# A change to a kernel

A Trainium2 kernel in raw Bass. Each change is traced through the code before it is run; then its result is given, and at the end why.

## The inputs

From the reference program:

~~~python
kernel_name = 'mk_perceiver_d2_seqx_r4_91a6d5'
~~~

The reference program's inputs, by name, type and shape:

~~~text
x: float32 [32, 64, 256]
ctx_1024: float32 [32, 1601, 256]
L0_xattn_W: float32 [256, 512]
L0_xattn_b: float32 [256]
L0_attn_Wq: float32 [256, 256]
L0_attn_bq: float32 [256]
L0_attn_Wk: float32 [256, 256]
L0_attn_bk: float32 [256]
L0_attn_Wv: float32 [256, 256]
L0_attn_bv: float32 [256]
L0_attn_Wo: float32 [256, 256]
L0_attn_bo: float32 [256]
L0_attn_slopes: float32 [16]
L0_ffn_w_gate: float32 [8, 256]
L0_ffn_w1: float32 [8, 256, 128]
L0_ffn_w2: float32 [8, 128, 256]
L0_ffn_w3: float32 [8, 256, 128]
L0_ffn_sw1: float32 [256, 256]
L0_ffn_sw2: float32 [256, 256]
L0_ffn_sw3: float32 [256, 256]
L0_ffn_expert_bias: float32 [8]
L1_xattn_Wq: float32 [256, 256]
L1_xattn_bq: float32 [256]
L1_xattn_Wk: float32 [256, 256]
L1_xattn_bk: float32 [256]
L1_xattn_Wv: float32 [256, 256]
L1_xattn_bv: float32 [256]
L1_xattn_Wo: float32 [256, 256]
L1_xattn_bo: float32 [256]
L1_attn_dw_w: float32 [256, 1, 4]
L1_attn_dw_b: float32 [256]
L1_attn_pw_w: float32 [256, 256]
L1_attn_pw_b: float32 [256]
L1_attn_conv_gamma: float32 [256]
L1_attn_gru_gamma: float32 [256]
L1_attn_ff_gamma: float32 [256]
L1_attn_w_hg: float32 [4, 64, 192]
L1_attn_w_out: float32 [4, 96, 64]
L1_attn_w_gate: float32 [256, 682]
L1_attn_w_value: float32 [256, 682]
L1_attn_w_ff_out: float32 [682, 256]
L1_ffn_w1: float32 [1024, 256]
L1_ffn_w2: float32 [256, 1024]
~~~

## The kernel

This version passes the check below. Parts that the changes do not touch are left out, as marked.

~~~python
from contextlib import ExitStack
import concourse.bass as bass
from concourse import mybir
F32 = mybir.dt.float32
BF16 = mybir.dt.bfloat16
ACT = mybir.ActivationFunctionType
ALU = mybir.AluOpType
AX = mybir.AxisListType
P = 128
B, S, D = 32, 64, 256
KEYS = 1601
H, HD = 16, 16
C = D // P
NT = B * S // P
G = 4
NG = NT // G
GT = G * P
LN_EPS = 1e-5
KT = (KEYS + P - 1) // P
KF = KEYS // P
# ... lines 21 to 24 left out
E, EH = 8, 128
# ... lines 26 to 33 left out
class Chain:
    def __init__(self, eng, sem, base=0):
        self.eng, self.sem, self.base, self.n = eng, sem, base, 0
    def __call__(self, ins):
        self.n += 1
        ins.then_inc(self.sem, 1)
    def wait(self, met=None):
        if met:
            hold(self.eng, self.sem, self.base + self.n, met)
        else:
            self.eng.wait_ge(self.sem, self.base + self.n)
def hold(eng, sem, value, passed):
    eng.wait_ge(sem, value)
    eng.sem_inc(passed)
class Space:
    def __init__(self, nc, ctx, tag):
        self.nc, self.ctx, self.tag = nc, ctx, tag
    def sem(self, name):
        return self.ctx.enter_context(self.nc.semaphore(f"{self.tag}_{name}"))
    def sb(self, name, shape, dt=F32):
        return self.ctx.enter_context(self.nc.sbuf_tensor(f"{self.tag}_{name}", shape, dt))
    def ps(self, name, shape, dt=F32):
        return self.ctx.enter_context(self.nc.psum_tensor(f"{self.tag}_{name}", shape, dt))
def phase_context_sums(nc, d, keep):
    with ExitStack() as ctx:
        sp = Space(nc, ctx, "p0")
        NB = 4
        buf = [sp.sb(f"ctx{n}", [P, KT, D]) for n in range(NB)]
# ... lines 62 to 65 left out
        c2 = sp.sb("c2", [B, D])
        sum_ps = sp.ps("sum_ps", [P, C, B])
        c2_ps = sp.ps("c2_ps", [B, D])
        landed = [sp.sem(f"ctx_landed{n}") for n in range(NB)]
        summed = [sp.sem(f"summed{n}") for n in range(NB)]
# ... lines 71 to 78 stand in the diff
                sync.dma_start(keep.x[:, :, :], d["x"].rearrange("(t p) f -> p t f", p=P)).then_inc(keep_in, 16)
                sync.dma_start(keep.ident[:, :], d["ident"]).then_inc(keep_in, 16)
                sync.dma_start(keep.mask[:, :], d["mask"]).then_inc(keep_in, 16)
                sync.dma_start(w2[:, :, :], d["l0w"][:, L0_W.index("xa_w2"), :, :]).then_inc(weights_in, 16)
                sync.dma_start(bias[:, :], d["xa_b"].partition_broadcast(B)).then_inc(weights_in, 16)
# ... lines 84 to 86 left out
                with sync.Fori(0, B // NB) as i:
                    for n in range(NB):
                        sync.wait_ge(reduced[n], i + 1)
                        src = d["ctx"][bass.ds(i * (NB * KEYS) + n * KEYS, KF * P), :]
                        sync.dma_start(buf[n][:, 0:KF, :], src.rearrange("(p t) f -> p t f", p=P)).then_inc(landed[n], 16)
                        tail = d["ctx"][bass.ds(i * (NB * KEYS) + n * KEYS + KF * P, KR), :]
                        sync.dma_start(buf[n][0:KR, KF, :], tail).then_inc(landed[n], 16)
                for buf_, src in keep.l0_loads:
                    sync.dma_start(buf_, src, allow_slow_non_contiguous=True).then_inc(keep.l0_in, 16)
                sync.wait_ge(c2_ready, 1)
                sync.dma_start(d["c2_scratch"], c2[:, :]).then_inc(c2_stored, 16)
# ... lines 98 to 105 stand in the diff
                for n in range(NB):
                    z = pool.memset(buf[n][:, KF, :], 0.0)
                pool.memset(keep.ones[:, :], 1.0)
                z = pool.memset(keep.neg_half[:, :], -0.5)
                z.then_inc(zeroed, 1)
            @block.tensor
            def _(pe):
                pe.wait_ge(zeroed, 1)
                with pe.Fori(0, B // NB) as i:
# ... lines 115 to 124 left out
                mm.then_inc(c2_mm, 1)
            @block.vector
            def _(dve):
                for n in (NB - 2, NB - 1):
                    dve.sem_inc(summed[n], 1)
                with dve.Fori(0, B // NB) as i:
                    for n in range(NB):
                        hold(dve, landed[n], i * 32 + 32, passed)
                        hold(dve, summed[(n - 2) % NB], i + 1, passed)
# ... lines 134 to 138 left out
                dve.wait_ge(c2_mm, 1)
                dve.wait_ge(weights_in, 32)
                dve.scalar_tensor_tensor(out=c2[:, :], in0=c2_ps[:, :], scalar=1.0 / KEYS, in1=bias[:, :],
                                         op0=ALU.mult, op1=ALU.add).then_inc(c2_ready, 1)
class LayerNorm:
    def __init__(self, sp, keep, per, met):
        self.met = met
        self.per, self.keep = per, keep
# ... lines 147 to 149 left out
        self.stats_ready, self.rstd_ready, self.norm_ready, self.turned, self.nT_ready, self.pool_eps = (
            sp.sem(n) for n in ("ln_stats_ready", "ln_rstd_ready", "ln_norm_ready", "ln_turned", "ln_nT_ready", "ln_eps"))
    def at(self, i, k):
        return i * self.per + (k + 1)
    def dve(self, dve, chain, i, k, x, out):
        for j in range(G):
            chain(dve.bn_stats(self.stats[:, j, :], x(j)))
        chain.wait(self.met)
        for j in range(G):
            last = dve.bn_aggr(self.mv[:, j, :], self.stats[:, j, :])
        last.then_inc(self.stats_ready, 1)
        dve.wait_ge(self.rstd_ready, self.at(i, k))
        for j in range(G):
            last = dve.tensor_scalar(out(j), x(j), self.mv[:, j, 0:1], self.rstd[:, j:j + 1], ALU.subtract, ALU.mult)
        last.then_inc(self.norm_ready, 1)
    def pool(self, pool, i, k):
        hold(pool, self.stats_ready, self.at(i, k), self.met)
        pool.tensor_scalar(self.rstd[:, :], self.mv[:, :, 1], LN_EPS, None, ALU.add).then_inc(self.pool_eps, 1)
        pool.wait_ge(self.pool_eps, self.at(i, k))
        pool.tensor_tensor(self.rstd[:, :], self.rstd[:, :], self.keep.neg_half[:, 0:G], ALU.pow)\
            .then_inc(self.rstd_ready, 1)
def phase_layer0(nc, d, keep):
    with ExitStack() as ctx:
        sp = Space(nc, ctx, "p1")
        W, wg, bq, bk, bv, bo, dist, slopes = keep.l0
# ... lines 175 to 177 left out
        nb = sp.sb("n", [P, G, D])
        nT = sp.sb("nT", [P, C, GT])
        bdq = sp.sb("bdq", [P, C, GT // S, 2, S])
        kT = sp.sb("kT", [P, C, GT])
        V = sp.sb("V", [P, G, D])
# ... lines 183 to 191 left out
        A = sp.ps("A", [P, 4, 512])
        Q = sp.ps("Q", [P, 4, 512])
        Y = A[:, 2:4, :]
        (prep_done, x_biased, y_ready, y_used, q_ready, k_ready, q_evac, k_evac, s_ready, s_used,
         shifted, exp_ready, p_ready, pt_turned, pt_ready, o_ready, o0_ready, oT_ready, hh_ready, th_ready,
         hT_ready, lg_ready, lg_used, dve_self, prep_self, first_kept) = (sp.sem(n) for n in (
             "prep_done", "x_biased", "y_ready", "y_used", "q_ready", "k_ready", "q_evac", "k_evac",
             "s_ready", "s_used", "shifted", "exp_ready", "p_ready", "pt_turned", "pt_ready", "o_ready", "o0_ready",
             "oT_ready", "hh_ready", "th_ready", "hT_ready", "lg_ready", "lg_used", "dve_self", "prep_self", "first_kept"))
        n_in = len(keep.l0_loads)
        met = keep.passed
        ln = LayerNorm(sp, keep, 3, met)
        def xt(i, j):
# ... lines 205 to 216 stand in the diff
                    ln.pool(pool, i, 1)
                    hold(pool, ln.norm_ready, ln.at(i, 1), met)
                    pool.tensor_tensor(group(keep.x, i), group(keep.x, i),
                                       bo[:, :].unsqueeze(1).to_broadcast([P, G, D]), ALU.add).then_inc(x_biased, 1)
# ... lines 221 to 230 stand in the diff
                    turn(0)
                    turn(1)
                    act.wait_ge(q_ready, i + 1)
                    for c in range(C):
                        for par in range(2):
                            last = act.activation(bdq[:, c, :, par, :], Q[:, c, :].rearrange("p (b q) -> p b q", q=S), ACT.Identity,
                                                  bias=bqm[:, c, par:par + 1], scale=keep.mask[:, 2 + par:3 + par])
                    last.then_inc(q_evac, 1)
                    for h in range(2):
                        act.wait_ge(shifted, 2 * i + h + 1)
                        act.activation(SA[h][:, :, :, :], SA[h][:, :, :, :], ACT.Exp).then_inc(exp_ready, 1)
                    for h in range(2):
                        act.wait_ge(pt_turned, 2 * i + h + 1)
                        act.activation(PT[:, 0, :, :].rearrange("p (c j) q -> p c (j q)", c=2), A[:, 0:2, :], ACT.Copy)\
                            .then_inc(pt_ready, 1)
                        act.wait_ge(o_ready, 2 * i + h + 1)
                        act.wait_ge(oT_ready, 2 * i + h + 1)
                        act.activation(O0[:, :, :, :].rearrange("p a g q -> p (a g) q"), Q[:, 2 * h:2 * h + 2, :].rearrange("p a (g e q) -> p (a g) e q", e=2, q=S)[:, :, 0, :],
                                       ACT.Copy, scale=keep.mask[:, 0:1]).then_inc(o0_ready, 1)
# ... lines 250 to 267 stand in the diff
                        for j in range(G):
                            for c in range(C):
                                mm = pe.matmul(Y[:, j // 2, (j % 2) * D:(j % 2 + 1) * D], src(c, j), w[:, c, :],
                                               start=(c == 0), stop=(c == C - 1))
                        mm.then_inc(y_ready, 1)
                    def columns(out, w):
                        for m in range(C):
                            for c in range(C):
                                mm = pe.matmul(out[:, m, :], w[:, c, m * P:(m + 1) * P], nT[:, c, :],
                                               start=(c == 0), stop=(c == C - 1))
# ... lines 278 to 284 stand in the diff
                    columns(Q[:, 0:2, :], W["wq"]).then_inc(q_ready, 1)
                    columns(Q[:, 2:4, :], W["wk"]).then_inc(k_ready, 1)
                    rows(tok, W["wv"], 1)
                    pe.wait_ge(q_evac, i + 1)
                    pe.wait_ge(k_evac, i + 1)
                    for h in range(2):
                        pe.wait_ge(s_used, 2 * i + h + 1)
                        for c in range(C):
                            for b in range(4):
                                for j in range(4):
                                    r, t0 = slice(32 * j, 32 * j + 32), (4 * h + b) * S
                                    mm = pe.matmul(Q[:, j, (4 * c + b) * S:(4 * c + b + 1) * S],
                                                   bdq[r, c, 4 * h + b, :, :].rearrange("p e q -> p (e q)"), kT[r, c, t0:t0 + S],
# ... lines 298 to 301 left out
                    for h in range(2):
                        pe.wait_ge(p_ready, 2 * i + h + 1)
                        for t in range(2):
                            for c in range(C):
                                for j in range(4):
                                    mm = pe.transpose(A[:, 2 * t + c, j * P:(j + 1) * P],
                                                      SA[h][:, j, 4 * c + 2 * t:4 * c + 2 * t + 2, :], keep.ident[:, :])
                        mm.then_inc(pt_turned, 1)
                        hold(pe, pt_ready, 4 * i + 2 * h + 2, met)
                        for t in range(2):
                            for c in range(C):
                                for e in range(2):
                                    for j in range(4):
                                        r = slice(S * e, S * e + S)
                                        mm = pe.matmul(Q[32 * j:32 * j + 32, 2 * h + e, (2 * t + c) * P:(2 * t + c + 1) * P],
# ... lines 317 to 321 left out
                    turn(2)
                    columns(Q[:, 0:2, :], W["sw1"])
                    columns(Q[:, 2:4, :], W["sw3"]).then_inc(hh_ready, 1)
                    for j in range(G):
                        for c in range(C):
                            mm = pe.matmul(A[:, 0, j * E:(j + 1) * E], tok(c, j), wg[:, c, :],
                                           start=(c == 0), stop=(c == C - 1))
                    mm.then_inc(lg_ready, 1)
# ... lines 330 to 339 stand in the diff
                    for par in range(2):
                        prep(dve.tensor_tensor(bqm[:, c, par:par + 1], bq[:, c:c + 1], keep.mask[:, 2 + par:3 + par], ALU.mult))
                prep(dve.tensor_tensor(alibi[:, :, :], dist[:, :].unsqueeze(1).to_broadcast([P, 8, S]),
                                       slopes[:, :].unsqueeze(2).to_broadcast([P, 8, S]), ALU.mult))
# ... lines 344 to 362 stand in the diff
                    dve.wait_ge(k_ready, i + 1)
                    for c in range(C):
                        last = dve.tensor_scalar(kT[:, c, :], Q[:, 2 + c, :], bk[:, c:c + 1], None, ALU.add)
                    last.then_inc(k_evac, 1)
                    dve.wait_ge(y_ready, 4 * i + 2)
                    dve.tensor_tensor(V[:, :, :], Y.rearrange("p a (b f) -> p (a b) f", b=2),
                                      bv[:, :].unsqueeze(1).to_broadcast([P, G, D]), ALU.add).then_inc(y_used, 1)
                    for h in range(2):
                        sa = SA[h][:, :, :, :].rearrange("p j g k -> p (j g) k")
                        dve.wait_ge(s_ready, 2 * i + h + 1)
                        for c in range(C):
                            ins = dve.tensor_tensor(
                                SA[h][:, :, 4 * c:4 * c + 4, :], Q[:, :, 4 * c * S:(4 * c + 4) * S].rearrange("p j (b k) -> p j b k", b=4),
                                alibi[:, 4 * c:4 * c + 4, :].unsqueeze(2).to_broadcast([P, 4, 4, S]), ALU.add)
                        ins.then_inc(s_used, 1)
# ... lines 378 to 391 left out
                    for h in range(2):
                        dve.wait_ge(pt_turned, 2 * i + h + 1)
                        dve.tensor_copy(PT[:, 1, :, :].rearrange("p (c j) q -> p c (j q)", c=2), A[:, 2:4, :])\
                            .then_inc(pt_ready, 1)
                        dve.wait_ge(o0_ready, 2 * i + h + 1)
                        for e in range(2):
                            ins = dve.scalar_tensor_tensor(
                                out=oT[:, h, :, e, :], in0=Q[:, 2 * h + e, :].rearrange("p (g a q) -> p g a q", a=2, q=S)[:, :, 1, :],
                                scalar=keep.mask[:, 1:2], in1=O0[:, e, :, :], op0=ALU.mult, op1=ALU.add)
                        ins.then_inc(oT_ready, 1)
# ... lines 402 to 407 stand in the diff
                    ch.wait()
                    dve.scalar_tensor_tensor(out=hT[:, :, :], in0=u[:, :, :], scalar=0.5, in1=Q[:, 2:4, :],
                                             op0=ALU.mult, op1=ALU.mult).then_inc(hT_ready, 1)
# ... lines 411 to 417 stand in the diff
        GE = E * E
        w13 = sp.sb("w13", [P, C, E, D])
        w2 = sp.sb("w2", [P, E, D])
        ebias = sp.sb("ebias", [P, E])
        pair = sp.sb("pair", [P, NT, 2])
# ... lines 423 to 454 left out
        (in_, shifted, exped, cnt_ready, tot_mm, first_mm, first_ready, tab_mm, tab_ready, table_in, onew_ready,
         one_ready, turned, oneT_ready, hh_ready, th_ready, hid_ready, sT_mm, sT_ready, out_mm, dve_self) = (
             sp.sem(n) for n in (
                 "in", "shifted", "exped", "cnt_ready", "tot_mm", "first_mm", "first_ready", "tab_mm", "tab_ready",
                 "table_in", "onew_ready", "one_ready", "turned", "oneT_ready", "hh_ready", "th_ready", "hid_ready",
                 "sT_mm", "sT_ready", "out_mm", "dve_self"))
        wsum_in, wsum_ready, wsum_mm = (sp.sem(n) for n in ("wsum_in", "wsum_ready", "wsum_mm"))
# ... lines 462 to 467 left out
        with nc.Block() as block:
# ... lines 469 to 495 left out
            def _(pe):
# ... lines 497 to 509 left out
                def turn(q):
                    if q >= 2:
                        pe.wait_ge(oneT_ready, q - 1)
                    for t in range(4):
                        mm = pe.transpose(X[q % 2][:, t, :], onew[:, 4 * q + t, :, :, :].rearrange("p s g e -> p (s g e)"),
                                          keep.ident[:, :])
                    mm.then_inc(turned, 1)
# ... lines 517 to 546 left out
            def _(dve):
# ... lines 548 to 598 left out
                for s in range(2):
                    last = dve.tensor_tensor(onew[:, :, s, :, :].rearrange("p t g e -> p t (g e)"),
# ... lines 601 to 603 left out
                def evac(q):
                    dve.wait_ge(turned, q + 1)
# ... lines 606 to 640 left out
def phase_queries(nc, d, keep):
    with ExitStack() as ctx:
        sp = Space(nc, ctx, "pq")
        wq, bq, bq4, bo = sp.sb("wq", [P, C, D]), sp.sb("bq", [P, C]), sp.sb("bq4", [P, C]), sp.sb("bo", [P, D])
        nb = sp.sb("n", [P, G, D])
        nT = sp.sb("nT", [P, C, GT])
        A, Q = sp.ps("A", [P, C, GT]), sp.ps("Q", [P, C, GT])
        passed = keep.passed
        in_, bias_ready, q_ready, q_evac, x_biased, dve_self = (sp.sem(n) for n in (
            "in", "bias_ready", "q_ready", "q_evac", "x_biased", "dve_self"))
        ln = LayerNorm(sp, keep, 1, passed)
        def xt(i, j):
            return keep.x.rearrange("p t f -> p (t f)")[:, bass.ds(i * (G * D) + j * D, D)]
        with nc.Block() as block:
# ... lines 655 to 668 left out
            def _(act):
                act.wait_ge(bias_ready, 1)
                with act.Fori(0, NG) as i:
                    act.wait_ge(ln.turned, ln.at(i, 0))
                    act.activation(nT[:, 0, :], A[:, 0, :], ACT.Copy).then_inc(ln.nT_ready, 1)
# ... lines 674 to 677 left out
                    last.then_inc(q_evac, 1)
            @block.tensor
            def _(pe):
                pe.wait_ge(in_, 48)
                with pe.Fori(0, NG) as i:
                    pe.wait_ge(ln.norm_ready, ln.at(i, 0))
# ... lines 684 to 686 left out
                    mm.then_inc(ln.turned, 1)
                    pe.wait_ge(ln.nT_ready, 2 * ln.at(i, 0))
                    pe.wait_ge(q_evac, i + 1)
# ... lines 690 to 694 left out
            def _(dve):
                dve.sem_inc(q_evac, 1)
                dve.wait_ge(in_, 48)
                dve.tensor_scalar(bq4[:, :], bq[:, :], HD ** -0.5, None, ALU.mult).then_inc(bias_ready, 1)
                PER = 4
                with dve.Fori(0, NG) as i:
                    ch = Chain(dve, dve_self, i * PER)
                    ln.dve(dve, ch, i, 0, lambda j: xt(i, j), lambda j: nb[:, j, :])
                    dve.wait_ge(ln.turned, ln.at(i, 0))
                    dve.tensor_copy(nT[:, 1, :], A[:, 1, :]).then_inc(ln.nT_ready, 1)
                    assert ch.n == PER
def phase_context_attention(nc, d, keep):
    with ExitStack() as ctx:
        sp = Space(nc, ctx, "p3")
# ... lines 709 to 713 left out
        NPR = 3
        W = {n: sp.sb(f"w_{n}", [P, C, D]) for n in ("wk", "wv", "wo")}
        bk, bv = sp.sb("bk", [P, C]), sp.sb("bv", [P, D])
# ... lines 717 to 724 left out
        V = [sp.sb(f"V{s}", [P, KT, D]) for s in range(2)]
# ... lines 726 to 740 left out
        O = sp.ps("O", [P, C, P])
        RY = sp.ps("RY", [P, 512])
        R, Y = RY[:, 0:C * S].rearrange("p (c q) -> p c q", c=C), RY[:, C * S:C * S + D]
        landed, turned, k1_ready, split, pool_self = (sp.sem(n) for n in (
            "rows_landed", "rows_turned", "k1_ready", "split", "pool_self"))
        stacked = [sp.sem(f"stacked{c}") for c in range(C)]
        passed = keep.passed
        (in_, cleared, m_filled, m_used, bd_ready, bd_free, s_filled, s_used, max_ready, exp_ready, t_filled, t_used,
         o_ready, o_used, spread_ready, r_ready, oT_ready, y_ready, y_used, dve_self) = (sp.sem(n) for n in (
# ... lines 750 to 753 left out
        NQ = len(KCH)
# ... lines 755 to 757 left out
        def turn(g):
            return [("turn", g, c) for c in range(C)]
# ... lines 760 to 772 left out
        def load(sync, batch):
            src = d["ctx"][bass.ds(batch * KEYS, KF * P), :]
            sync.dma_start(rows[:, 0:KF, :], src.rearrange("(p t) f -> p t f", p=P)).then_inc(landed, 16)
            sync.dma_start(rows[0:KR, KF, :], d["ctx"][bass.ds(batch * KEYS + KF * P, KR), :]).then_inc(landed, 16)
# ... lines 777 to 786 left out
        def fill(pe, f, s, batch):
# ... lines 788 to 790 left out
            if kind == "turn":
# ... lines 792 to 797 left out
                if f == LAST_TURN:
                    pe.wait_ge(m_filled, F + 1)
                    pe.sem_inc(turned, 1)
# ... lines 801 to 816 left out
        def drain(dve, f, s, batch):
# ... lines 818 to 820 left out
            if kind == "turn":
                n = (min(4 * a + 4, KT) - 4 * a) * P
                ins = dve.tensor_copy(rowsT[:, b, 4 * a * P:4 * a * P + n], bank[:, 0:n])
            elif kind == "key":
# ... lines 825 to 828 left out
                ins = dve.scalar_tensor_tensor(out=rest[a % 2][:, 0:kn], in0=bank[:, 0:kn], scalar=bk[:, b:b + 1],
                                               in1=parts[b][0][:, k0:k0 + kn], op0=ALU.add, op1=ALU.subtract)
            else:
                n = min(2 * a + 2, KT) - 2 * a
                ins = dve.tensor_tensor(V[s][:, 2 * a:2 * a + n, :], bank[:, 0:n * D].rearrange("p (t f) -> p t f", t=n),
                                        bv[:, :].unsqueeze(1).to_broadcast([P, n, D]), ALU.add)
            ins.then_inc(m_used, 1)
        def first_part(act, f, s, batch, earlier=True):
# ... lines 837 to 843 left out
            act.activation(parts[b][0][:, k0:k0 + kn], M[(s + f) % 2][:, 0:kn], ACT.Identity, bias=bk[:, b:b + 1]).then_inc(k1_ready, 1)
# ... lines 845 to 858 left out
        with nc.Block() as block:
            @block.sync
            def _(sync):
                for n in W:
                    sync.dma_start(W[n][:, :, :], d["l1w"][:, L1_W.index(n), :, :]).then_inc(in_, 16)
                sync.dma_start(bk[:, :], d["l1bk"]).then_inc(in_, 16)
# ... lines 865 to 869 left out
                sync.wait_ge(turned, 1)
# ... lines 871 to 873 left out
                def body(i, last):
                    for s in range(2):
                        if not last:
                            hold(sync, turned, 2 * i + s + 2, passed)
                            load(sync, 2 * i + s + 2)
                        if not (last and s == 1):
                            for c in range(C):
                                hold(sync, s_filled, NQ * (16 * i + 8 * s + UC * (c + 1)), passed)
                                stack_keys(sync, 2 * i + s + 1, c)
                pairs_of_batches(sync, body)
            @block.gpsimd
            def _(pool):
# ... lines 886 to 895 left out
                def queries(ch, i, s):
# ... lines 897 to 905 left out
                    for j in range(UC):
                        r = slice(32 * j, 32 * j + 32)
                        for k, slots in enumerate(((0, 0, 0, 1), (2, 1))):
                            for to, part in enumerate(slots):
                                ins = pool.tensor_tensor(qs[s][32 * to:32 * to + 32, k, :, j, :, :],
# ... lines 911 to 920 left out
                PER = 2 * (5 + C * NQ)
                def body(i, last):
                    ch = Chain(pool, pool_self, i * PER + start.n)
                    queries(ch, i, 1)
                    parts_of(ch, 2 * i + 1)
                    if not last:
                        queries(ch, i + 1, 0)
                        parts_of(ch, 2 * i + 2)
                        assert ch.n == PER, ch.n
                pairs_of_batches(pool, body)
            @block.tensor
            def _(pe):
# ... lines 933 to 971 left out
                def body(i, last):
# ... lines 973 to 1013 left out
            def _(act):
# ... lines 1015 to 1024 left out
                def turned_out(i, s, u, which=range(NQ)):
                    g = 16 * i + 8 * s + u
                    for n in which:
                        w = (min(4 * n + 4, KT) - 4 * n) * P
                        act.wait_ge(t_filled, NQ * g + n + 1)
                        act.activation(probT[u % UC][:, 4 * n * P:4 * n * P + w], T[n % 2][:, 0:w], ACT.Copy).then_inc(t_used, 1)
                def body(i, last):
                    for s in range(2):
                        def prepared(k, m):
                            for f in list(slot(k))[m]:
                                if not (last and s == 1):
                                    first_part(act, f, 1 - s, 2 * i + s + 1)
                        for u in range(U):
                            prepared(u, slice(0, 1))
                            if u:
                                turned_out(i, s, u - 1, range(NQ - 2))
                            prepared(u, slice(1, 2))
                            exps(i, s, u)
                            if u:
                                turned_out(i, s, u - 1, range(NQ - 2, NQ))
                            prepared(u, slice(2, None))
                        prepared(U, slice(0, 1))
                        turned_out(i, s, U - 1, range(NQ - 2))
                        prepared(U, slice(1, None))
                        turned_out(i, s, U - 1, range(NQ - 2, NQ))
                        prepared(U + 1, slice(None))
                pairs_of_batches(act, body)
            @block.vector
            def _(dve):
# ... lines 1054 to 1062 left out
                PER = 4
                def body(i, last):
                    ch = Chain(dve, dve_self, i * PER)
                    for s in range(2):
                        def prepared(k, m=slice(None)):
                            for f in list(slot(k))[m]:
                                if not (last and s == 1):
                                    drain(dve, f, 1 - s, 2 * i + s + 1)
                        for u in range(U):
                            g = 16 * i + 8 * s + u
                            for n, (k0, kn) in enumerate(KCH):
                                hold(dve, s_filled, NQ * g + n + 1, passed)
                                ins = dve.tensor_tensor_reduce(prob[u % NPR][:, k0:k0 + kn], Sc[n % 2][:, 0:kn], zeros[:, 0:kn], 1.0, -3.0e38,
                                                               ALU.add, ALU.max, mx[u % NPR][:, n:n + 1])
                                ins.then_inc(s_used, 1)
                            dve.wait_ge(s_used, NQ * (g + 1) + 2)
                            dve.tensor_reduce(nmx[u % NPR][:, :], mx[u % NPR][:, :], AX.X, ALU.max, negate=True).then_inc(max_ready, 1)
                            prepared(u)
                        prepared(U)
                        dve.wait_ge(exp_ready, 16 * i + 8 * (s + 1))
                        ch(dve.reciprocal(rsum[:, :], sums[s][:, :]))
                        ch.wait()
                        dve.tensor_tensor(spreadr[:, :, :], rsum[:, :].unsqueeze(2).to_broadcast([P, U, 2 * HD]),
                                          maskd[:, :].unsqueeze(1).to_broadcast([P, U, 2 * HD]), ALU.mult).then_inc(spread_ready, 1)
                        prepared(U + 1, slice(0, 1))
                        dve.wait_ge(o_ready, 2 * (2 * i + s) + 2)
                        ch(dve.tensor_scalar(o0[:, :, :], O[:, :, 0:S], keep.mask[:, 0:1], None, ALU.mult))
                        ch.wait()
                        ins = dve.scalar_tensor_tensor(out=o1[:, :, :], in0=O[:, :, S:P], scalar=keep.mask[:, 1:2], in1=o0[:, :, :],
                                                       op0=ALU.mult, op1=ALU.add)
                        ins.then_inc(o_used, 1)
                        dve.wait_ge(o_used, 2 * i + s + 2)
                        dve.wait_ge(r_ready, 2 * i + s + 1)
                        dve.tensor_tensor(oT[:, :, s * S:(s + 1) * S], R, o1[:, :, :], ALU.mult).then_inc(oT_ready, 1)
                        prepared(U + 1, slice(1, None))
                    hold(dve, y_ready, i + 1, passed)
                    xi = keep.x.rearrange("p t f -> p (t f)")
                    xi = xi[:, i * D:(i + 1) * D] if last else xi[:, bass.ds(i * D, D)]
                    dve.tensor_tensor(xi, Y, xi, ALU.add).then_inc(y_used, 1)
                    assert ch.n == PER, ch.n
                pairs_of_batches(dve, body)
def phase_layer1(nc, d, keep):
    with ExitStack() as ctx:
        sp = Space(nc, ctx, "p4")
        NB = GT // S
# ... lines 1108 to 1124 left out
        nT = sp.sb("nT", [P, C, GT])
# ... lines 1126 to 1139 left out
        A, Q = sp.ps("A", [P, 4, 512]), sp.ps("Q", [P, 4, 512])
        Y = A[:, 2:4, :]
        passed = keep.passed
        (small_in, in_, cleared, prep, sq_ready, floor_ready, rs_ready, rb_ready, turned, nT_ready, cv_ready, y_biased,
         x_joined, y_ready, y_used, hg_ready, tanh_ready, z_ready, h_ready, ff_filled, tf_ready, ff_ready, xq_ready, xq_turned,
         xqT_ready, up_ready, gelu_ready, hq_ready, hq_turned, hqT_ready, dve_self, pool_self) = (sp.sem(n) for n in (
# ... lines 1146 to 1149 left out
        ln = LayerNorm(sp, keep, 2, passed)
# ... lines 1151 to 1156 left out
        def xt(i, j):
            return keep.x.rearrange("p t f -> p (t f)")[:, bass.ds(i * (G * D) + j * D, D)]
        def xg(i):
            return keep.x[:, bass.ds(i * G, G), :]
        def groups(eng, body):
            with eng.Fori(0, NG - 1) as i:
                body(i, False)
            body(NG - 1, True)
# ... lines 1165 to 1167 left out
        with nc.Block() as block:
            @block.sync
            def _(sync):
                for t, src in ((dw, d["dw"]), (dwb, d["dwb"]), (gam, d["gam"])):
                    sync.dma_start(full(t), src).then_inc(small_in, 16)
                for t, src in loads:
                    sync.dma_start(full(t), src).then_inc(in_, 16)
            @block.gpsimd
            def _(pool):
                pool.memset(uT[:, :, :, 0:K - 1], 0.0)
                pool.tensor_copy(identb[:, :], keep.ident[:, :]).then_inc(cleared, 1)
# ... lines 1179 to 1183 left out
                def start(ch, i):
                    rms(ch, i, 0)
                    hold(pool, rb_ready, 3 * i + 1, passed)
                    pool.tensor_tensor(first[:, :, :], first[:, :, :], pwb[:, :].unsqueeze(1).to_broadcast([P, G, D]), ALU.add)\
                        .then_inc(y_biased, 1)
                ln.pool(pool, 0, 0)
                begin = Chain(pool, pool_self)
                pool.wait_ge(in_, n_in)
                start(begin, 0)
                def body(i, last):
                    ch = Chain(pool, pool_self, i * 3 + begin.n)
                    rms(ch, i, 1)
                    for r in range(2):
                        hold(pool, tanh_ready, 2 * i + r + 1, passed)
                        pool.tensor_scalar(z[r][:, :, :], tg[r][:, :, :], 0.5, 0.5, ALU.mult, ALU.add).then_inc(z_ready, 1)
                    rms(ch, i, 2)
                    hold(pool, rb_ready, 3 * i + 3, passed)
                    pool.tensor_tensor(y[:, :, :], y[:, :, :], xg(i), ALU.add).then_inc(x_joined, 1)
                    if not last:
                        ln.pool(pool, i, START)
                        start(ch, i + 1)
                        assert ch.n == 3
                    ln.pool(pool, i, own(last))
                groups(pool, body)
            @block.scalar
            def _(act):
                act.wait_ge(prep, 1)
                def start(i):
                    act.wait_ge(turned, 3 * i + 1)
                    act.activation(uT[:, 0, :, K - 1:], A[:, 0, :].rearrange("p (b l) -> p b l", l=S), ACT.Copy).then_inc(nT_ready, 1)
                start(0)
                def body(i, last):
                    act.wait_ge(turned, 3 * i + 2)
                    act.activation(nT[:, 0, :], A[:, 0, :], ACT.Copy, scale=gam[:, 1, 0:1]).then_inc(nT_ready, 1)
                    for r in range(2):
                        src = (Q, A)[r]
                        act.wait_ge(hg_ready, 2 * i + r + 1)
                        act.activation(tg[r][:, :, :], src[:, 2:4, :], ACT.Tanh, scale=0.5)
                        act.activation(thid[r][:, :, :], src[:, 0:2, :], ACT.Tanh, scale=0.5).then_inc(tanh_ready, 1)
                    act.wait_ge(turned, 3 * i + 3)
                    act.activation(nT[:, 0, :], A[:, 0, :], ACT.Copy, scale=gam[:, 2, 0:1]).then_inc(nT_ready, 1)
                    for f in range(FC):
                        act.wait_ge(ff_filled, FC * i + f + 1)
                        act.activation(tf[f % 2][:, :], Q[:, 2 * (f % 2), :], ACT.Tanh, scale=0.5).then_inc(tf_ready, 1)
                    if not last:
                        start(i + 1)
                    def turned_hidden(j):
                        act.wait_ge(hq_turned, G * i + j + 1)
                        act.activation(hqT[j % 2][:, :, :].rearrange("p c t -> p (c t)"), A[:, 1, :].bitcast(BF16), ACT.Copy).then_inc(hqT_ready, 1)
                    for j in range(G):
                        act.wait_ge(up_ready, G * i + j + 1)
                        act.activation(hb[j % 2][:, :], Q[:, 2 * (j % 2):2 * (j % 2) + 2, :], ACT.Gelu, scale=gs[:, j:j + 1])\
                           .then_inc(gelu_ready, 1)
                        if j:
                            turned_hidden(j - 1)
                    turned_hidden(G - 1)
                groups(act, body)
            @block.tensor
            def _(pe):
                def turn(i, k):
                    pe.wait_ge(rb_ready, 3 * i + k + 1)
                    for c in range(C):
                        for j in range(G):
                            mm = pe.transpose(A[:, c, j * P:(j + 1) * P], rb[:, j, c * P:(c + 1) * P], keep.ident[:, :])
                    mm.then_inc(turned, 1)
                turn(0, 0)
                pe.wait_ge(in_, n_in)
                def body(i, last):
# ... lines 1252 to 1259 left out
                    pe.wait_ge(nT_ready, 6 * i + 4)
# ... lines 1261 to 1274 left out
                    pe.wait_ge(nT_ready, 6 * i + 6)
# ... lines 1276 to 1292 left out
                    if not last:
                        pe.wait_ge(nT_ready, 6 * i + 8)
# ... lines 1295 to 1326 left out
            def _(dve):
# ... lines 1328 to 1345 left out
                def convolve(ch, i):
                    dve.wait_ge(turned, 3 * i + 1)
                    dve.tensor_copy(uT[:, 1, :, K - 1:], A[:, 1, :].rearrange("p (b l) -> p b l", l=S)).then_inc(nT_ready, 1)
                    dve.wait_ge(nT_ready, 6 * i + 2)
# ... lines 1350 to 1352 left out
                    for k in range(1, K):
                        ch.wait()
                        for c in range(C):
                            ins = dve.scalar_tensor_tensor(out=cvv[:, c, :, :], in0=uT[:, c, :, k:k + S], scalar=dw[:, c, k:k + 1],
# ... lines 1357 to 1359 left out
                    ins.then_inc(cv_ready, 1)
                ln.dve(dve, pc, 0, 0, lambda j: xt(0, j), lambda j: first[:, j, :])
                dve.wait_ge(ln.norm_ready, 1)
# ... lines 1363 to 1365 left out
                PER = 66
                def body(i, last):
# ... lines 1368 to 1378 left out
                    dve.wait_ge(turned, 3 * i + 2)
                    dve.tensor_scalar(nT[:, 1, :], A[:, 1, :], gam[:, 1, 1:2], None, ALU.mult).then_inc(nT_ready, 1)
                    for r in range(2):
                        src = (Q, A)[r]
# ... lines 1383 to 1396 left out
                    dve.wait_ge(turned, 3 * i + 3)
                    dve.tensor_scalar(nT[:, 1, :], A[:, 1, :], gam[:, 2, 1:2], None, ALU.mult).then_inc(nT_ready, 1)
                    for f in range(FC):
# ... lines 1400 to 1404 left out
                        if f == 1 and not last:
                            ln.dve(dve, ch, i, START, lambda j: xt(i + 1, j), lambda j: first[:, j, :])
                        if f == 3 and not last:
                            hold(dve, ln.norm_ready, ln.at(i, START), passed)
# ... lines 1409 to 1414 left out
                    hold(dve, dve_self, i * PER + BASE + ch.n, passed)
                    dve.sem_inc(y_used, 1)
                    ln.dve(dve, ch, i, own(last), lambda j: xt(i, j), lambda j: y[:, j, :])
                    dve.wait_ge(ln.norm_ready, ln.at(i, own(last)))
# ... lines 1419 to 1428 left out
                    dve.tensor_copy(xqT[:, :, :].rearrange("p c t -> p (c t)"), A[:, 0, :].bitcast(BF16)).then_inc(xqT_ready, 1)
                    def down(j):
                        hold(dve, y_ready, YU * i + 4 + j, passed)
                        dve.scalar_tensor_tensor(out=xt(i, j), in0=Y[:, j % 2, 0:D], scalar=es[:, j:j + 1], in1=xt(i, j),
# ... lines 1433 to 1446 left out
                    hold(dve, y_used, YU * i + 1 + YU, passed)
                    assert last or ch.n == PER, ch.n
                groups(dve, body)
class Keep:
    def __init__(self, nc, ctx):
        def sb(name, shape):
            return ctx.enter_context(nc.sbuf_tensor(f"keep_{name}", shape, F32))
        self.x = sb("x", [P, NT, D])
        self.ident = sb("ident", [P, P])
# ... lines 1456 to 1458 left out
        self.w1q = ctx.enter_context(nc.sbuf_tensor("keep_w1q", [P, C, F1], BF16))
        self.w2q = ctx.enter_context(nc.sbuf_tensor("keep_w2q", [P, F1C, D], BF16))
        self.wfac = sb("wfac", [P, 2])
        self.passed = ctx.enter_context(nc.semaphore("passed"))
def layer0_inputs(nc, d, keep, ctx):
    def sb(name, shape):
        return ctx.enter_context(nc.sbuf_tensor(f"l0_{name}", shape, F32))
    W = {n: sb(f"w_{n}", [P, C, D]) for n in L0_W if n != "xa_w2"}
    wg, bq, bk = sb("wg", [P, C, E]), sb("bq", [P, C]), sb("bk", [P, C])
    bv, bo = sb("bv", [P, D]), sb("bo", [P, D])
    dist, slopes = sb("dist", [P, S]), sb("slopes", [P, 8])
# ... lines 1470 to 1475 stand in the diff
        (dist[:, :], d["dist"]),
        (slopes[0:S, :], head_pairs[0].partition_broadcast(S)), (slopes[S:P, :], head_pairs[1].partition_broadcast(S))]
def program(nc, d, out):
    with ExitStack() as ctx:
        keep = Keep(nc, ctx)
        with ExitStack() as routed:
            keep.first = routed.enter_context(nc.sbuf_tensor("keep_first", [E, NG, D], F32))
            keep.logits = routed.enter_context(nc.sbuf_tensor("keep_logits", [P, NT, E], F32))
            with ExitStack() as early:
                keep.c2bc = early.enter_context(nc.sbuf_tensor("keep_c2bc", [P, NT, D], F32))
# ... lines 1486 to 1489 left out
        with ExitStack() as late:
            keep.qT = late.enter_context(nc.sbuf_tensor("keep_qT", [P, C, B * S], F32))
# ... lines 1492 to 1495 left out
def phase_store(nc, keep, out):
    with nc.semaphore("out_stored") as stored, nc.Block() as block:
# ... lines 1498 to 1501 left out
def kernel(**inputs):
# ... lines 1503 to 1519 left out
    ins = {
        "x": a["x"].reshape(B * S, D),
        "ctx": a["ctx_1024"].reshape(B * KEYS, D),
        "ident": np.eye(P, dtype=f),
# ... lines 1524 to 1533 left out
    ins.update({
# ... lines 1535 to 1573 left out
~~~

## The check

Each version is built for the chip and then run in the instruction-level simulator with its race detector on. The run must end, and the outputs must be finite and agree with the reference within bounds. A version can fail by a data race, a semaphore race, a deadlock, NaN or inf, wrong values, a read of memory that it has not written, or a refusal by the build. The simulator fills memory that was never written with NaN and refuses most reads of bytes that still belong to an earlier tile.

## Change 1, to the kernel above

~~~diff
--- before.py
+++ after.py
@@ -71,8 +71,8 @@
         reduced = [sp.sem(f"reduced{n}") for n in range(NB)]
         weights_in, zeroed, sumT_ready = (sp.sem(n) for n in ("weights_in", "zeroed", "sumT_ready"))
         passed = keep.passed
-        c2_mm, c2_ready, c2_stored, keep_in, bc_in = (sp.sem(n) for n in (
-            "c2_mm", "c2_ready", "c2_stored", "keep_in", "bc_in"))
+        c2_mm, c2_ready, c2_stored, keep_in = (sp.sem(n) for n in (
+            "c2_mm", "c2_ready", "c2_stored", "keep_in"))
         with nc.Block() as block:
             @block.sync
             def _(sync):
@@ -98,8 +98,7 @@
                 sync.wait_ge(c2_stored, 16)
                 for h in range(2):
                     src = d["c2_scratch"].rearrange("(t h) f -> h t f", h=2)[h].partition_broadcast(S)
-                    sync.dma_start(keep.c2bc[h * S:(h + 1) * S, :, :], src).then_inc(bc_in, 16)
-                sync.wait_ge(bc_in, 32)
+                    sync.dma_start(keep.c2bc[h * S:(h + 1) * S, :, :], src).then_inc(keep.c2_in, 16)
                 sync.wait_ge(keep_in, 48)
             @block.gpsimd
             def _(pool):
@@ -205,12 +204,17 @@
             return keep.x.rearrange("p t f -> p (t f)")[:, bass.ds(i * (G * D) + j * D, D)]
         def group(t, i):
             return t[:, bass.ds(i * G, G), :]
+        def groups(eng, body):
+            with eng.Fori(0, NG - 1) as i:
+                body(i, False)
+            body(NG - 1, True)
         with nc.Block() as block:
             @block.gpsimd
             def _(pool):
+                ln.pool(pool, 0, 0)
                 pool.wait_ge(weights_in, 16 * n_in)
-                with pool.Fori(0, NG) as i:
-                    ln.pool(pool, i, 0)
+                pool.wait_ge(keep.c2_in, 32)
+                def body(i, last):
                     hold(pool, ln.norm_ready, ln.at(i, 0), met)
                     pool.tensor_tensor(group(keep.x, i), group(keep.x, i), group(keep.c2bc, i), ALU.add)\
                         .then_inc(x_biased, 1)
@@ -221,10 +225,13 @@
                     ln.pool(pool, i, 2)
                     hold(pool, ln.norm_ready, ln.at(i, 2), met)
                     pool.tensor_copy(keep.first[:, bass.ds(i, 1), :], nb[0:E, 0:1, :]).then_inc(first_kept, 1)
+                    if not last:
+                        ln.pool(pool, i, 3)
+                groups(pool, body)
             @block.scalar
             def _(act):
                 act.wait_ge(prep_done, 1)
-                with act.Fori(0, NG) as i:
+                def body(i, last):
                     def turn(k):
                         act.wait_ge(ln.turned, ln.at(i, k))
                         act.activation(nT[:, 0, :], A[:, 0, :], ACT.Copy).then_inc(ln.nT_ready, 1)
@@ -250,18 +257,20 @@
                     turn(2)
                     act.wait_ge(hh_ready, i + 1)
                     act.activation(th[:, :, :], Q[:, 0:2, :], ACT.Tanh, scale=0.5).then_inc(th_ready, 1)
+                groups(act, body)
             @block.tensor
             def _(pe):
+                def turn_rows(i, k):
+                    pe.wait_ge(ln.norm_ready, ln.at(i, k))
+                    for c in range(C):
+                        for j in range(G):
+                            mm = pe.transpose(A[:, c, j * P:(j + 1) * P], nb[:, j, c * P:(c + 1) * P], keep.ident[:, :])
+                    mm.then_inc(ln.turned, 1)
+                turn_rows(0, 0)
                 pe.wait_ge(weights_in, 16 * n_in)
-                with pe.Fori(0, NG) as i:
+                def body(i, last):
                     def turn(k):
-                        pe.wait_ge(ln.norm_ready, ln.at(i, k))
-                        for c in range(C):
-                            for j in range(G):
-                                mm = pe.transpose(A[:, c, j * P:(j + 1) * P],
-                                                  nb[:, j, c * P:(c + 1) * P],
-                                                  keep.ident[:, :])
-                        mm.then_inc(ln.turned, 1)
+                        turn_rows(i, k)
                         pe.wait_ge(ln.nT_ready, 2 * ln.at(i, k))
                     def rows(src, w, k):
                         pe.wait_ge(y_used, 4 * i + k + 1)
@@ -278,7 +287,7 @@
                         return mm
                     def tok(c, j):
                         return nT[:, c, j * P:(j + 1) * P]
-                    turn(0)
+                    pe.wait_ge(ln.nT_ready, 2 * ln.at(i, 0))
                     rows(tok, W["xa_w1"], 0)
                     turn(1)
                     pe.wait_ge(hT_ready, i + 1)
@@ -330,10 +339,18 @@
                     pe.wait_ge(hT_ready, i + 2)
                     rows(lambda c, j: hT[:, c, j * P:(j + 1) * P], W["sw2"], 3)
                     pe.wait_ge(lg_used, i + 1)
+                    if not last:
+                        turn_rows(i, 3)
+                groups(pe, body)
             @block.vector
             def _(dve):
                 for free in (y_used, hT_ready, s_used, oT_ready, first_kept):
                     dve.sem_inc(free, 1)
+                def start(ch, i, k, x):
+                    hold(dve, first_kept, i + 1 + k // 3, met)
+                    ln.dve(dve, ch, i, k, x, lambda j: nb[:, j, :])
+                begin = Chain(dve, dve_self)
+                start(begin, 0, 0, lambda j: xt(0, j))
                 dve.wait_ge(weights_in, 16 * n_in)
                 prep = Chain(dve, prep_self)
                 for c in range(C):
@@ -344,19 +361,20 @@
                 prep.wait()
                 dve.engine_nop().then_inc(prep_done, 1)
                 PER = 19
-                with dve.Fori(0, NG) as i:
-                    ch = Chain(dve, dve_self, i * PER)
+                def body(i, last):
+                    ch = Chain(dve, dve_self, i * PER + begin.n)
+                    def turned_out(k):
+                        dve.wait_ge(ln.turned, ln.at(i, k))
+                        dve.tensor_copy(nT[:, 1, :], A[:, 1, :]).then_inc(ln.nT_ready, 1)
                     def norm(k):
                         ln.dve(dve, ch, i, k, lambda j: xt(i, j), lambda j: nb[:, j, :])
-                        dve.wait_ge(ln.turned, ln.at(i, k))
-                        dve.tensor_copy(nT[:, 1, :], A[:, 1, :]).then_inc(ln.nT_ready, 1)
+                        turned_out(k)
                     def add_rows(k):
                         dve.wait_ge(y_ready, 4 * i + k + 1)
                         ins = dve.tensor_tensor(group(keep.x, i), Y.rearrange("p a (b f) -> p (a b) f", b=2), group(keep.x, i), ALU.add)
                         ins.then_inc(y_used, 1)
                         hold(dve, y_used, 4 * i + k + 2, met)
-                    hold(dve, first_kept, i + 1, met)
-                    norm(0)
+                    turned_out(0)
                     dve.wait_ge(x_biased, 2 * i + 1)
                     add_rows(0)
                     norm(1)
@@ -402,6 +420,8 @@
                     dve.wait_ge(x_biased, 2 * i + 2)
                     add_rows(2)
                     norm(2)
+                    if not last:
+                        start(ch, i, 3, lambda j: xt(i + 1, j))
                     dve.wait_ge(th_ready, i + 1)
                     ch(dve.scalar_tensor_tensor(out=u[:, :, :], in0=th[:, :, :], scalar=1.0, in1=Q[:, 0:2, :],
                                                 op0=ALU.add, op1=ALU.mult))
@@ -411,7 +431,8 @@
                     dve.wait_ge(lg_ready, i + 1)
                     dve.tensor_copy(group(keep.logits, i), A[:, 0, 0:G * E].rearrange("p (j e) -> p j e", j=G)).then_inc(lg_used, 1)
                     add_rows(3)
-                    assert ch.n == PER, ch.n
+                    assert last or ch.n == PER, ch.n
+                groups(dve, body)
 def phase_experts(nc, d, keep):
     with ExitStack() as ctx:
         sp = Space(nc, ctx, "p2")
@@ -1470,6 +1491,7 @@
     head_pairs = d["slopes"].rearrange("(j a) -> a j", a=2)
     keep.l0 = W, wg, bq, bk, bv, bo, dist, slopes
     keep.l0_in = ctx.enter_context(nc.semaphore("l0_in"))
+    keep.c2_in = ctx.enter_context(nc.semaphore("c2_in"))
     keep.l0_loads = [(W[n][:, :, :], d["l0w"][:, L0_W.index(n), :, :]) for n in W] + [
         (wg[:, :, :], d["l0wg"]), (bq[:, :], d["l0bq"]), (bk[:, :], d["l0bk"]),
         (bv[:, :], d["l0bv"].partition_broadcast(P)), (bo[:, :], d["l0bo"].partition_broadcast(P)),
~~~

### Trace

1. Hunks in order.
 - Phase 0 names: `bc_in` removed.
 - Phase 0 sync: the two broadcasts into `keep.c2bc` now increment `keep.c2_in`, and `sync.wait_ge(bc_in, 32)` is gone.
 - Layer 0 pool: `ln.pool(pool, 0, 0)` comes first, then the weights wait, then `pool.wait_ge(keep.c2_in, 32)`. `groups` peels the last trip, and `ln.pool(pool, i, 3)` closes each non-last trip.
 - Scalar: the body goes through `groups`.
 - Tensor: `turn_rows(0, 0)` precedes the weights wait, the body opens with an `nT_ready` wait, and `turn_rows(i, 3)` follows the `lg_used` wait (A banks 0 and 1).
 - Vector: `start` for group 0 comes before prep. The body opens with `turned_out(0)`, and `start(ch, i, 3, ...)` sits after `norm(2)`. The Chain base gains `begin.n`, and the assert is relaxed for the last trip.
 - `layer0_inputs`: new semaphore `c2_in`.

2. Trip counts. NT = 32*64/128 = 16 and NG = 4. `groups` runs i = 0, 1, 2 in Fori and then i = 3 as an int. Normalisation 0 of group 0 comes from `start(begin, 0, 0, ...)`, and groups 1, 2, 3 from k = 3 in trips 0, 1, 2. With `per` = 3, `at(i, 3)` = 3i+4 = `at(i+1, 0)`: 4, 7, 10. Totals reach 12 at `at(3, 2)`. Pool, PE and DVE each make three extra calls and one opening call, so the counts match. `bass.ds` with an int is legal, as layer 1's `xg(i)` shows with its peeled body.

3. Is `c2bc` read before it lands? Its only printed reader is the pool add, after `pool.wait_ge(keep.c2_in, 32)`. Two DMAs at 16 each make 32. The Trainium skill's DMA page says that only the full increment means all data landed, and warns about partial counts with two DMAs on one semaphore. Here 32 is the full total of both, so no partial count can satisfy it. The source `c2_scratch` is covered by `sync.wait_ge(c2_stored, 16)`. The memory of `c2bc` belongs to `early`, not to p0, so p1 buffers do not overlap it, and the pool wait precedes its release.

4. Does `c2_in` exist in time? It is created beside `keep.l0_in`, which phase 0 already increments through `keep.l0_in` together with `keep.l0_loads`. The call itself is in left-out lines, but it must precede phase 0 for those attributes. Semaphore use is one more during p1 (26 + 6 and a few kept), below the 256 on the core, of which some are reserved.

5. Early inputs. DVE reads `xt(0, j)`, PE reads `keep.ident` and pool reads `keep.neg_half` before the weights wait. `x`, `ident` and `mask` are covered by the retained `sync.wait_ge(keep_in, 48)` at the end of phase 0's Block. `neg_half` is written by pool in that Block. None of them comes from `l0_loads`. `W`, `bq` and `dist` are still read only after the weights waits on DVE and PE. Act waits for `prep_done`, and DVE reaches prep after `start(begin, ...)`, which needs only pool's `ln.pool(pool, 0, 0)`. Pool runs that before its own weights and `c2_in` waits, so nothing is circular.

6. `nb` overwrite. `start(ch, i, 3, ...)` writes `nb` while pool may still copy `nb[0:E, 0:1, :]` into `keep.first`. The hold asks for `first_kept` >= i+1+1 = i+2. The initial `sem_inc` gives 1, and copies in trips 0..i add i+1, hence i+2 only after trip i's copy. At i = 0 it is 2, at i = 2 it is 4. In `begin`, k//3 = 0 asks for 1, met by DVE's own increment. PE's reads of `nb` for k = 2 end with `turned` at 3i+3, on which `turned_out(2)` waited. This closes.

7. `stats`, `mv`, `rstd`. The k = 3 `bn_stats` follows k = 2's `rstd_ready` wait, which implies that `bn_aggr` finished. The new `bn_aggr` writes `mv` after k = 2's `tensor_scalar` reads; those finished with `norm_ready`, then PE's `turned`, then DVE's wait. Pool rewrites `rstd` after `stats_ready` >= 3i+4, later still. `pool_eps` is waited at 3i+4 with exactly one increment per call.

8. Could DVE and pool block each other at k = 3? Pool order: `ln.pool(pool, i, 2)`, norm_ready hold 3i+3, copy, `ln.pool(pool, i, 3)`. DVE order: norm 2, `first_kept` i+2, stats, `rstd_ready` 3i+4. Each wait is served by something already passed, so no cycle. PE meanwhile needs `hT_ready` i+2, which DVE supplies after `start`, and `start` needs nothing further from PE. PE reaches `turn_rows(i, 3)` only after `lg_used`, which DVE issues without waiting for that transpose.

9. `keep.x`. DVE reads group i+1 in trip i, whose rows nobody has written since the load. Pool's c2 bias of group i+1 waits for `norm_ready` 3i+4, set by the last `tensor_scalar` reading x. Pool can then run into trip i+1 while DVE adds rows 3 into group i: different rows (for i = 0, t = 4..7 against 0..3). `x_biased` may reach 2i+3 early, but DVE's `x_biased` 2i+2 wait stood before norm 2, so no wait is skipped by it. Next trip DVE waits for 2(i+1)+1 = 2i+3, exact.

10. PSUM A. `turn_rows(i, 3)` writes banks 0 and 1. Gate logits lie in bank 0, read by DVE's `tensor_copy` to `keep.logits`, and `pe.wait_ge(lg_used, i + 1)` stands just before. Initial `lg_used` is 0 (not in the `free` list), so i+1 requires trip i's copy. The k = 2 reads by Act (bank 0) and DVE (bank 1) were waited through `nT_ready` 2(3i+3). DVE's `add_rows(3)` may run concurrently, on Y = banks 2 and 3. The Trainium skill's PSUM page ties collisions to the same bank and quadrant, so there is none here. Each transpose overwrites and accumulates nothing.

11. `nT`. Act and DVE overwrite it for group i+1 after `turned` 3i+4. That increment rides on a transpose issued after PE's `sw1`, `sw3` and `wg` matmuls, and the Trainium skill's TensorE page states that matmuls complete in program order. PE then waits for `nT_ready` 2*at(i+1, 0) = 6i+8 before rows 0. At i = 0 the wait is 2. Could a different increment meet it? Act's or DVE's next one needs `turned` 3i+5, which PE posts later in `turn(1)`. Likewise `norm_ready` 3i+5 needs pool's next `rstd`. The waits stay unambiguous.

12. Chain. `begin.n` = G = 4. The body loses 4 from norm 0 and gains 4 in `start`, so 19 holds for non-last trips; the last reaches 15, excused by `last or`. Trip 0 norm 1 waits 4+4 = 8, and trip 1 starts at 23 = 4+19. Lines 378-391 are left out; only `ch` uses are visible around them.

13. `u` and `hT`: their writes stay on DVE, after `start`, with `th_ready` and `ch.wait()` as before. Act's `turn(0)` keeps its place, and DVE's `turned_out(0)` supplies the other half. Last trip: no `start`, no `ln.pool` 3, no `turn_rows` 3, all three gated by `not last`.

14. Weighing. No fault was found. The riskiest access is the early overwrite of `nb` by group i+1, closed by `hold(dve, first_kept, i + 1 + k // 3, met)`. Next is the transpose into bank 0, closed by the `lg_used` wait. The remaining doubt lies in unseen lines and in the semaphore crossing phases, which follows `l0_in`. The forecast is a pass.

Verdict before the run: it passes the check (chance of passing: 91 in 100).

### Result

The version deadlocked.

~~~text
DeadlockException: Deadlock detected!
simulate(): machine quiescent with 23 timeline(s) still parked — deadlock:
  core 0 I-1085: parked on SemWait { wait: SyncWait { sync_type: semaphore, id: 151, ant_name: Some("p1_ln_turned"), wait_mode: sem_ge_reg, wait_value: None, wait_reg: Some("DVE_tmp_1082") }, receive_overhead_ns: 7 }
  core 0 I-1373: parked on SemWait { wait: SyncWait { sync_type: semaphore, id: 97, ant_name: Some("barrier_Pool_Activation_PE_DVE_SP_release"), wait_mode: sem_ge_imm, wait_value: Some(1), wait_reg: None }, receive_overhead_ns: 0 }
  core 0 I-358: parked on SemWait { wait: SyncWait { sync_type: semaphore, id: 148, ant_name: Some("p1_ln_stats_ready"), wait_mode: sem_ge_reg, wait_value: None, wait_reg: Some("Pool_tmp_355") }, receive_overhead_ns: 8 }
  core 0 I-396: parked on SemWait { wait: SyncWait { sync_type: semaphore, id: 151, ant_name: Some("p1_ln_turned"), wait_mode: sem_ge_reg, wait_value: None, wait_reg: Some("Activation_tmp_393") }, receive_overhead_ns: 8 }
  core 0 I-776: parked on SemWait { wait: SyncWait { sync_type: semaphore, id: 150, ant_name: Some("p1_ln_norm_ready"), wait_mode: sem_ge_reg, wait_value: None, wait_reg: Some("PE_tmp_773") }, receive_overhead_ns: 29 }
[cut]
~~~

## Trying a fix

DVE and Act wait on `p1_ln_turned`, Pool on `p1_ln_stats_ready`, PE on `p1_ln_norm_ready`. These four targets are registers, and the message is cut. The vector body's parameter `last` is rebound by `last = dve.tensor_scalar(kT[:, c, :], ...)`. By `if not last:` it holds an instruction, likely truthy, so `start(ch, i, 3, ...)` is never emitted. Pool and PE have no rebinding and keep k = 3. By the end of trip 0 three normalisations have run; Pool then wants `stats_ready` 4, PE `norm_ready` 4, and Act and DVE, in trip 1, `turned` 4. The `if not last:` line set it off; the rebound name also disarms `assert last or ch.n == PER`. A repair must keep the flag intact. Renaming the parameter does so whatever the left-out lines assign; renaming only the `kT` result might not. Act's body has the same clash, unread today.

~~~diff
--- before.py
+++ after.py
@@ -232,5 +232,5 @@
             def _(act):
                 act.wait_ge(prep_done, 1)
-                def body(i, last):
+                def body(i, final):
                     def turn(k):
                         act.wait_ge(ln.turned, ln.at(i, k))
@@ -362,5 +362,5 @@
                 dve.engine_nop().then_inc(prep_done, 1)
                 PER = 19
-                def body(i, last):
+                def body(i, final):
                     ch = Chain(dve, dve_self, i * PER + begin.n)
                     def turned_out(k):
@@ -421,5 +421,5 @@
                     add_rows(2)
                     norm(2)
-                    if not last:
+                    if not final:
                         start(ch, i, 3, lambda j: xt(i + 1, j))
                     dve.wait_ge(th_ready, i + 1)
@@ -432,5 +432,5 @@
                     dve.tensor_copy(group(keep.logits, i), A[:, 0, 0:G * E].rearrange("p (j e) -> p j e", j=G)).then_inc(lg_used, 1)
                     add_rows(3)
-                    assert last or ch.n == PER, ch.n
+                    assert final or ch.n == PER, ch.n
                 groups(dve, body)
 def phase_experts(nc, d, keep):
~~~

With `final` intact, DVE emits `start` in trips 0 to 2 and supplies `stats_ready` and `norm_ready` 4, 7 and 10, which Pool and PE await. The assert is live again: moving four counted instructions from normalisation 0 to `start` keeps 19. The early writes of `nb` and the early reads of `keep.x` now run for the first time; `first_kept` and `norm_ready` order them. A hidden race in left-out lines is the remaining risk, and it is small. Chance of passing: 91 in 100.

The patched version passed the check.

The run confirms that the flag reaches `if not final:` intact and that `start` in trips 0 to 2 brings no further fault; the patched version was not run on a chip. The patch cures the fault and gives up nothing. The scalar hunk was not tested alone and changes no instruction. "now run for the first time" holds for groups 1 to 3; `start(begin, 0, 0, ...)` already ran for group 0. "Pool and PE have no rebinding" rests, for PE, partly on left-out lines. "whatever the left-out lines assign" goes too far: a left-out line of the vector body that assigned `final` would undo the repair in the same way.

## Why change 1 failed

The rule is Python's and shows in the printed code: a parameter is an ordinary local name, and an assignment anywhere in the same function replaces it for the lines after. Before the change the vector loop was a plain `with dve.Fori(0, NG) as i:`, with no flag to lose. A chip would hang too, since the increment is absent from the program.

The trace in hindsight. Step 13 went wrong: "all three gated by `not last`" took the name to hold the parameter at each test, without following it through the body. Step 2 had already credited normalisation 0 of groups 1 to 3 to "k = 3 in trips 0, 1, 2", and step 8 traced vector waits of a `start` that was never emitted. Step 12 computed the intended 19 and 15 and accepted `last or` as an excuse for the last trip, though the rebound name switched the check off in the loop as well; trip 1's base is 23 in the built program too, but there only 4 + 15 = 19 increments come before that trip. Step 1 had likewise called the assert relaxed for the last trip alone. Step 14 placed the remaining doubt in unseen lines and in the semaphore that crosses phases, while the deciding lines were printed.

The `last` in `LayerNorm.dve` is harmless, being local to that method. The checks of `nb`, `stats`, `keep.x`, bank 0 and `nT` in steps 6, 7, 9, 10 and 11 reason about the intended program, in which the `start` of k = 3 exists, and the patched version's pass fits them. Where they say what the vector engine does in that `start`, as step 9 does with "DVE reads group i+1 in trip i", they are false of the version that was run.

To carry over. When a loop body becomes a function with a flag parameter, search the whole body, unchanged lines included, for assignments to that name before trusting `if not last:` or an assert that begins with `last or`.
